# A change to a kernel

A Trainium2 kernel in raw Bass. Each change is traced through the code before it is run; then its result is given, and at the end why.

## The inputs

From the reference program:

~~~python
kernel_name = 'mk_decoder_postln_d1_seqx_r4_4f0264'
~~~

The reference program's inputs, by name, type and shape:

~~~text
x: float32 [1, 2048, 256]
ctx_1024: float32 [1, 1601, 256]
L0_attn_rotation_params: float32 [16, 16]
L0_attn_entangle_params: float32 [16, 16]
L0_xattn_Wq: float32 [256, 256]
L0_xattn_bq: float32 [256]
L0_xattn_Wk: float32 [256, 256]
L0_xattn_bk: float32 [256]
L0_xattn_Wv: float32 [256, 256]
L0_xattn_bv: float32 [256]
L0_xattn_Wo: float32 [256, 256]
L0_xattn_bo: float32 [256]
L0_ffn_weight_q: int8 [256, 256]
L0_ffn_weight_scale: float32 [256]
L0_ffn_bias: float32 [256]
~~~

## The kernel

This version passes the check below. Parts that the changes do not touch are left out, as marked.

~~~python
from contextlib import ExitStack
import math
import numpy as np
import concourse.bass as bass
from concourse import mybir
P = 128
F32 = mybir.dt.float32
BF16 = mybir.dt.bfloat16
I32 = mybir.dt.int32
ALU = mybir.AluOpType
ACT = mybir.ActivationFunctionType
AX = mybir.AxisListType
L, D, H, DH = 2048, 256, 16, 16
NT = L // P
LC = 1601
NCT = (LC + P - 1) // P
CT = D // P
ROWS = 6 * DH
KROWS = ROWS + 3
RING = 4
LOOPS = 3
UNITS = 16
AHEAD = 19
CHUNK = 512
NF = 9
EPS = 1e-5
TOPK = int(2 * math.log(L))
# ... lines 28 to 30 left out
K_PARTS = [(0, 3, 0), (48, 2, 0), (80, 1, 0)]
Q_PARTS = [(0, 1, 0), (16, 1, 0), (32, 1, 0), (48, 1, 1), (64, 1, 1), (80, 1, 2)]
LOADS = len(K_PARTS) + len(Q_PARTS)
def tables():
    f1 = np.arange(NF)
    a, b = np.arange(P), np.arange(P)
    ang = 2 * np.pi * ((a[:, None, None] * (f1[None, :, None] + 16 * b[None, None, :])) % L) / L
    c, s = np.cos(ang), np.sin(ang)
    t1 = np.stack([c, s, -s], axis=2)
    t2 = np.stack([c.transpose(2, 1, 0), s.transpose(2, 1, 0)], axis=2)
    wt = np.where((f1 == 0) | (f1 == 8), 1.0, 2.0)
    ang16 = 2 * np.pi * ((f1[:, None] * np.arange(16)[None, :]) % 16) / 16
    w16 = np.stack([np.cos(ang16), -np.sin(ang16)], 1) * wt[:, None, None] / (L * D)
    e16 = np.stack([np.cos(ang16), np.sin(ang16)], 1) * wt[:, None, None] / L
    sgn = np.where(a < 64, 1.0, -1.0)
    sel = np.zeros((P, 68))
    for g in range(4):
        sel[32 * g + np.arange(17), 17 * g + np.arange(17)] = 1
    f = np.float32
    return {
        "tab_fwd": t1.astype(f), "tab_inv": t2.astype(f),
# ... lines 52 to 59 stand in the diff
    base = (nc.sbuf_base + 31) // 32 * 32
    KB = 1024
    names = [0]
    def sb(off, shape, dt=F32):
        names[0] += 1
        return nc.alloc_sbuf_tensor_at(f"t{names[0]}", shape, dt, offset=base + off)
    O_X, O_Y, O_KV, O_KQ = 0, 16 * KB, 32 * KB, 64 * KB
    O_SP, O_P, O_OSB, O_V = 88 * KB, 120 * KB, 136 * KB, 140 * KB
    O_T1, O_T2, O_FR, O_S = 146 * KB, 160 * KB, 170 * KB, 186 * KB
    class Region:
        def __init__(self, at, end):
            self.at, self.end = at, end
        def __call__(self, shape, dt=F32):
            size = int(np.prod(shape[1:])) * {F32: 4, BF16: 2, I32: 4}[dt]
            t = sb(self.at, shape, dt)
            self.at += (size + 31) // 32 * 32
            assert base + self.at <= base + self.end, (self.at, self.end)
            return t
    xT = sb(O_Y, [P, CT, L])
# ... lines 79 to 85 stand in the diff
    y_sb = x_sb
    o_ring = [O_KQ, O_KQ + 8 * KB, O_KQ + 16 * KB, O_Y]
    k_ring = [sb(o, [P, L], BF16) for o in o_ring]
    q_ring = [sb(o + 4 * KB, [P, L], BF16) for o in o_ring]
    probs = [sb(O_P + 2 * KB * n, [P, CHUNK]) for n in range(8)]
    o_sb = [sb(O_OSB + 2 * KB * n, [P, CHUNK]) for n in range(2)]
    v_ring = [sb(O_Y + 8 * KB + 2 * KB * b, [P, NT, 32]) for b in range(RING)]
    kv = sb(O_KV, [P, NT, 2 * D])
    kvy = sb(O_SP, [P, 16, 2 * D])
    tab_fwd = sb(O_T1, [P, NF, 3, P])
    tab_inv = sb(O_T2, [P, NF, 2, P])
    mid = Region(O_FR, O_FR + 16 * KB)
    attn = [sb(O_V + KB * b, [P, NT, DH]) for b in range(RING)]
    bo_b, ws_b, fb_b = mid([P, D]), mid([P, D]), mid([P, D])
    wffn_words, wffn = mid([P, CT, 2 * D], I32), mid([P, CT, D], BF16)
    w16, e16, e16s = mid([18, 16]), mid([1, 16 * 18]), mid([1, 16 * 18])
    sign, rj, ri, hh, hf = mid([P, 2]), mid([P, NF, 4]), mid([P, NF, 2]), mid([P, NF, 4]), mid([P, NF, 3])
    u_sb, uT = mid([P, 18]), mid([18, P])
    mv, rstd, expo = mid([P, NT, 2]), mid([P, NT]), mid([P, NT])
    stats = mid([P, NT, 6])
# ... lines 106 to 113 stand in the diff
    csum, gvec, bb, extra = small([P, CT]), small([P, CT]), small([1, 1]), small([1, 1])
    assert base + O_S + 5 * KB + 700 <= 212863
    x1 = sb(O_X, [P, NT, D])
    spec = sb(O_KV, [P, NF, 5, D])
    gtab = sb(O_KV + 46 * KB, [P, NF, 2, P])
    y1 = sb(O_P, [P, 16, D])
    scr1 = sb(O_Y, [P, 16, D])
    c_row = sb(O_OSB, [1, L])
    junk = sb(O_OSB + 8 * KB, [P, 2, D])
    c2_row, e_row, w_row = (sb(O_SP + 8 * KB * n, [1, L]) for n in range(3))
    gtmp = sb(O_OSB, [P, 2, 2, P])
    c_big = sb(O_OSB, [P, 8, D])
    z = sb(O_SP, [P, NF, 2, D])
    zs = sb(O_SP + 18 * KB, [P, 30, D])
    x2 = sb(O_Y, [P, NT, D])
    x2b = sb(O_KV, [P, NT, D])
    xq = sb(O_KV + 16 * KB, [P, 4, D])
    xqc = sb(O_KV + 20 * KB, [P, 4, D])
    xqb = sb(O_KV + 24 * KB, [P, NT, D], BF16)
    xqT = sb(O_KV + 32 * KB, [P, NT, D], BF16)
    y3 = sb(O_SP, [P, NT, D])
    x3 = sb(O_X, [P, NT, D])
    ps = ctx.enter_context(nc.psum_tensor("ps", [P, 8, CHUNK], F32))
    mx_ps = [ps[:, 0:2, :], ps[:, 2:4, :]]
    ex_ps = [ps[:, 4, :], ps[:, 5, :]]
    o_ps = [ps[:, 6 + n, :] for n in range(2)]
    out_t = [ps[:, 6 + n, 0:NT * 17].rearrange("p (s c d) -> p s c d", s=4, d=17) for n in range(2)]
    mt_ps = [ps[:, 6 + n, 384:448].bitcast(BF16) for n in range(2)]
    ks = nc.dram_tensor("k_parts", [3, D, L], BF16, kind="Internal").ap()
    qs = nc.dram_tensor("q_parts", [3, D, L], BF16, kind="Internal").ap()
    sems = {}
    def S(name):
# ... lines 146 to 157 stand in the diff
    block = ctx.enter_context(nc.Block())
    def load(sp, b, h):
        for r, n, m in K_PARTS:
            sp.dma_start(k_ring[b][r:r + DH * n, :], ks[m:m + n, bass.ds(h * DH, DH), :]).then_inc(kq_loaded[b], 16)
        for r, n, m in Q_PARTS:
            sp.dma_start(q_ring[b][r:r + DH * n, :], qs[m:m + n, bass.ds(h * DH, DH), :]).then_inc(kq_loaded[b], 16)
    def rows(sp, b, h):
        sp.wait_ge(S("mT_copied"), h + 1)
# ... lines 166 to 200 stand in the diff
            h = it * RING + hb
            if more_rows:
                rows(sp, (hb + 1) % RING, h + 1)
            if more_loads:
                sp.wait_ge(S("quads_done"), (h + 1) * UNITS + 2)
                load(sp, hb % RING, h + RING)
        with sp.Fori(0, LOOPS) as it:
            for hb in range(RING):
                step(it, hb, True, True)
# ... lines 210 to 212 left out
        o_v = out.rearrange("(n p) c -> p n c", p=P)
        for n in range(4):
            sp.wait_ge(S("x3_ready"), 4 * n + 4)
            sp.dma_start(o_v[:, 4 * n:4 * n + 4, :], x3[:, 4 * n:4 * n + 4, :]).then_inc(S("stored"), 16)
        sp.wait_ge(S("stored"), 64)
# ... lines 218 to 225 stand in the diff
                    pe.matmul(ps[:, e, half * D:(half + 1) * D], wl[:, c, e * P:(e + 1) * P], wr[:, c, :],
                              start=(c == 0), stop=(c == CT - 1))
        for half, (bl, wr) in enumerate(((bkc, wqT), (bvc, wo))):
            for c in range(CT):
                pe.matmul(ps[0:1, 2, half * D:(half + 1) * D], bl[:, c:c + 1], wr[:, c, :],
                          start=(c == 0), stop=(c == CT - 1))
        for e in range(CT):
            for c in range(CT):
                pe.matmul(ps[:, 3, e:e + 1], wkT[:, c, e * P:(e + 1) * P], bqc[:, c:c + 1],
                          start=(c == 0), stop=(c == CT - 1))
# ... lines 236 to 252 stand in the diff
                k0 = half * 1024 + n * CHUNK
                last = pe.matmul(mx_ps[half][:, n, :], q_ring[b][0:ROWS, tile * P:(tile + 1) * P],
                                 k_ring[b][0:ROWS, k0:k0 + CHUNK], start=True, stop=True)
            last.then_inc(S("mx_ready"), 1)
        def turn_maxima(h, bank):
            pe.wait_ge(S("split_ready"), h + 1)
            pe.transpose(mt_ps[bank], msplit[:, :, :].rearrange("p m t -> p (m t)"), identb[:, :])\
              .then_inc(S("mT_ready"), 1)
        def exponents(b, c, j, e):
            pe.wait_ge(S("probs_ready"), e + 1)
            pe.matmul(ex_ps[c % 2], k_ring[b][0:KROWS, j * P:(j + 1) * P],
                      q_ring[b][0:KROWS, c * CHUNK:(c + 1) * CHUNK], start=True, stop=True).then_inc(S("scores_ready"), 1)
        def values(it, n):
            hb, j = n // UNITS, n % UNITS
            if j == 0:
                pe.wait_ge(S("mT_copied"), it * RING + hb + 1)
            pe.wait_ge(S("probs_ready"), (it * (RING * UNITS) + n) * 4 + 6)
            for c in range(4):
                last = pe.matmul(o_ps[hb % 2][32 * c:32 * c + 32, :], v_ring[hb % RING][:, j, :],
                                 probs[4 * (n % 2) + c][:, :], start=(j == 0), stop=(j == UNITS - 1))
            last.then_inc(S("quads_done"), 1)
        def turn_out(h, bank):
            pe.wait_ge(S("o_copied"), h + 1)
            for s in range(4):
# ... lines 277 to 303 stand in the diff
                b, h = hb % RING, it * RING + hb
                g = n + AHEAD
                mb, tile, use = g // UNITS % RING, g % UNITS, (it * (RING * UNITS) + g) * 2
                e = it * (RING * UNITS * 4) + 4 * n
                if j == 0:
                    pe.wait_ge(m_rows[b], (it + hb // RING) * 16 + 16)
                    pe.wait_ge(S("v_ready"), h + 1)
                exponents(b, 0, j, e)
                exponents(b, 1, j, e + 1)
                if n:
                    values(it, n - 1)
                exponents(b, 2, j, e + 2)
                exponents(b, 3, j, e + 3)
                if j == 1 and hb:
                    turn_out(h - 1, (hb - 1) % 2)
                if j == 13 and (hb + 1) * UNITS < end:
                    pe.wait_ge(S("attn_ready"), h)
# ... lines 321 to 327 stand in the diff
            turn_out(it * RING + count - 1, (count - 1) % 2)
        with pe.Fori(0, LOOPS) as it:
            heads(it, RING, 1 << 30)
        heads(LOOPS, H - LOOPS * RING, (H - LOOPS * RING) * UNITS)
        def forward(src, f, re, im):
# ... lines 333 to 336 left out
                pe.matmul(re, tab_fwd[:, f, 2, :], src[:, SLOT_I[f], :], start=False, stop=True)
            last = pe.matmul(im, tab_fwd[:, f, 1, :], yr, start=True, stop=not odd)
            if odd:
                last = pe.matmul(im, tab_fwd[:, f, 0, :], src[:, SLOT_I[f], :], start=False, stop=True)
            return last
# ... lines 342 to 348 stand in the diff
            forward(kvy, f, ps[:, b, :], ps[:, b + 1, :]).then_inc(S("kvf_ps"), 1)
        pe.wait_ge(S("probs_ready"), H * 64 + 2)
        pe.wait_ge(S("attn_ready"), H)
        for n, f in enumerate(F_ORDER):
            pe.wait_ge(S("y1_ready" if f % 2 else "y1_even"), 1)
# ... lines 354 to 358 left out
            forward(y1, f, ps[:, b, 0:D], ps[:, b, D:2 * D]).then_inc(S("x1f_ps"), 1)
        pe.wait_ge(S("rj_ready"), 4)
        pe.wait_ge(S("kvf_sb"), 3 * NF)
        for f in range(NF):
            o = ps[:, 0, 2 * f:2 * f + 2]
# ... lines 364 to 367 left out
        pe.transpose(ps[0:18, 1, 0:P], u_sb[:, :], ident[:, :]).then_inc(S("u_ps"), 1)
        pe.wait_ge(S("u_sb"), 2)
        for t in range(16):
            last = pe.matmul(ps[0:1, 2 + t // 4, t % 4 * P:t % 4 * P + P], w16[:, t:t + 1], uT[:, :],
# ... lines 372 to 375 left out
        for t in range(16):
            last = pe.matmul(ps[:, 0, 0:18], w_row[0:1, t * P:(t + 1) * P], e16s[0:1, 18 * t:18 * t + 18],
# ... lines 378 to 380 left out
        for f in range(NF):
            o = ps[:, 1, 2 * f:2 * f + 2]
# ... lines 383 to 386 left out
        for n, f in enumerate(F_ORDER):
# ... lines 388 to 391 left out
            o = ps[:, 2 + n % 6, 0:w]
# ... lines 393 to 402 left out
        def product(t):
# ... lines 404 to 406 left out
            for c in range(CT):
                last = pe.matmul(ps[:, 4 + t % 4, 0:D], xqT[:, t, c * P:(c + 1) * P], wffn[:, c, :],
                                 start=(c == 0), stop=(c == CT - 1))
            last.then_inc(S("ffn_ps"), 1)
        for t in range(NT):
# ... lines 412 to 414 left out
            for c in range(CT):
                last = pe.transpose(ps[:, t % 4, 64 * c:64 * (c + 1)].bitcast(BF16), xqb[:, t, c * P:(c + 1) * P],
                                    identb[:, :])
            last.then_inc(S("xqT_ps"), 1)
            if t:
                product(t - 1)
        product(NT - 1)
# ... lines 422 to 466 stand in the diff
            if r == 0:
                act.wait_ge(S("quads_done"), it * (RING * UNITS) + n + 1)
            act.activation(probs[4 * (n % 2) + r][:, :], ex_ps[r % 2], ACT.Exp).then_inc(S("probs_ready"), 1)
        def copy_out(h, bank):
            act.wait_ge(S("quads_done"), (h + 1) * UNITS + 2)
            act.activation(o_sb[bank][:, :], o_ps[bank], ACT.Copy).then_inc(S("o_copied"), 1)
        def heads(it, count, end):
            for n in range(count * UNITS):
                hb, j = n // UNITS, n % UNITS
                h = it * RING + hb
                exps(it, n, 0)
                exps(it, n, 1)
                if j == 14 and (hb + 1) * UNITS < end:
                    copy_turned(h + 1, (hb + 1) % 2, (m_rows[hb % RING], (it + hb // RING) * 16 + 16))
                exps(it, n, 2)
                exps(it, n, 3)
                if j == 0 and hb:
                    copy_out(h - 1, (hb - 1) % 2)
            copy_out(it * RING + count - 1, (count - 1) % 2)
# ... lines 486 to 491 stand in the diff
            for m in range(2):
                act.activation(spec[:, f, m:m + 3:2, :], ps[:, b + m, :].rearrange("p (a c) -> p a c", a=2), ACT.Copy)\
                   .then_inc(S("kvf_sb"), 1)
            act.activation(spec[:, f, 4, :], ps[:, b, D:2 * D], ACT.Copy, scale=-1.0).then_inc(S("kvf_sb"), 1)
        act.wait_ge(S("u_ps"), 1)
        act.activation(u_sb[:, :], ps[:, 0, 0:18], ACT.Copy).then_inc(S("u_sb"), 1)
        act.wait_ge(S("u_ps"), 2)
        act.activation(uT[:, :], ps[0:18, 1, 0:P], ACT.Copy).then_inc(S("u_sb"), 1)
        act.wait_ge(S("corr_ps"), 1)
        act.activation(c_row[0:1, :], ps[0:1, 2:6, :], ACT.Copy).then_inc(S("corr_sb"), 1)
# ... lines 502 to 504 left out
        for n, f in enumerate(F_ORDER):
            if n >= 2:
                act.wait_ge(S("g_ready"), 2 * (n - 1))
            act.activation(gtmp[:, n % 2, :, :], tab_inv[:, f, :, :], ACT.Copy, scale=hf[:, f, 0:1])\
               .then_inc(S("g_tmp"), 1)
        for n, f in enumerate(F_ORDER):
            act.wait_ge(S("z_ps"), n + 1)
            w = 1 if f in (0, 8) else 2
            act.activation(z[:, f, 0:w, :], ps[:, 2 + n % 6, 0:w * D].rearrange("p (a c) -> p a c", a=w), ACT.Copy)\
               .then_inc(S("z_sb"), 1)
        def copy_xqT(t):
            act.wait_ge(S("xqT_ps"), t + 1)
            act.activation(xqT[:, t, :], ps[:, t % 4, 0:P].bitcast(BF16), ACT.Copy).then_inc(S("xqT_sb"), 1)
        for t in range(NT):
# ... lines 519 to 521 left out
            act.activation(xq[:, t % 4, :], x2[:, t, :], ACT.Copy, bias=ROUND, scale=xinv[:, t:t + 1])\
# ... lines 523 to 528 left out
    def _(pool):
        chain = [0]
        def link(ins):
            chain[0] += 1
            ins.then_inc(S("pool_chain"), 1)
            pool.wait_ge(S("pool_chain"), chain[0])
        def tt(o, a, b, op):
# ... lines 536 to 552 stand in the diff
                pool.wait_ge(S("quads_done"), (h - RING + 1) * UNITS + 2)
            pool.tensor_copy(v_ring[h % RING][:, :, 0:DH], x_sb[:, :, h * DH:(h + 1) * DH]).then_inc(S("v_ready"), 1)
        def residual(h):
            pool.wait_ge(S("attn_ready"), h + 1)
            tt(y_sb[:, :, h * DH:(h + 1) * DH], attn[h % RING][:, :, :], x_sb[:, :, h * DH:(h + 1) * DH], ALU.add)\
                .then_inc(S("attn_used"), 1)
        def even_side(x, y, s):
            link(tt(s[:, 0:4, :], y[:, 0:4, :], y[:, 4:8, :], ALU.add))
            link(tt(s[:, 4:8, :], y[:, 0:4, :], y[:, 4:8, :], ALU.subtract))
            link(tt(s[:, 8:10, :], s[:, 0:2, :], s[:, 2:4, :], ALU.add))
            link(tt(y[:, 2:4, :], s[:, 0:2, :], s[:, 2:4, :], ALU.subtract))
            link(tt(y[:, 0, :], s[:, 8, :], s[:, 9, :], ALU.add))
            link(tt(y[:, 1, :], s[:, 8, :], s[:, 9, :], ALU.subtract))
            link(tt(s[:, 8, :], s[:, 5, :], s[:, 7, :], ALU.subtract))
# ... lines 567 to 575 stand in the diff
            yield
            even_side(x, y, s)
            link(scaled(s[:, 8:10, :], s[:, 8:10, :], R2))
            link(tt(y[:, 4, :], s[:, 4, :], s[:, 8, :], ALU.add))
            link(tt(y[:, 5, :], s[:, 4, :], s[:, 8, :], ALU.subtract))
# ... lines 581 to 608 left out
                    link(tt(y[:, o + 3, :], s[:, 8, :], s[:, 10, :], ALU.subtract))
                else:
                    link(tt(y[:, o + 1, :], s[:, 9, :], s[:, 7, :], ALU.subtract))
                    link(tt(y[:, o + 3, :], s[:, 10, :], s[:, 8, :], ALU.subtract))
                yield
# ... lines 614 to 619 stand in the diff
            residual(h)
            if h + RING < H:
                take_values(h + RING)
        for _ in work:
            pass
# ... lines 625 to 632 left out
        pool.sem_inc(S("y1_even"), 1)
# ... lines 634 to 665 left out
        pool.sem_inc(S("osum_ready"), 1)
# ... lines 667 to 676 left out
    def _(dve):
        chain = [0]
        def link(ins):
            chain[0] += 1
            ins.then_inc(S("dve_chain"), 1)
# ... lines 682 to 729 stand in the diff
            dve.tensor_tensor(msplit[:, 2, :], mrest[:, :], msplit[:, 1, :], ALU.subtract).then_inc(S("split_ready"), 1)
        def normalise(b, h, bank):
            dve.wait_ge(S("outt_ready"), h + 1)
            dve.reciprocal(recip[:, bank, :, :], out_t[bank][:, :, :, 16]).then_inc(S("recip_ready"), 1)
            dve.wait_ge(S("recip_ready"), h + 1)
            dve.wait_ge(S("attn_used"), h + 1)
            dve.tensor_tensor(attn[b][:, :, :].rearrange("p (c s) d -> p s c d", s=4), out_t[bank][:, :, :, 0:DH],
# ... lines 737 to 746 stand in the diff
                tile, h = g % UNITS, it * RING + n // UNITS
                if g < end:
                    for half in range(2):
                        reduce_max(half, tile, (it * (RING * UNITS) + g) * 2 + half)
                    if tile == UNITS - 1:
                        split(it * RING + g // UNITS)
                if n % UNITS == 2 and n > 2:
                    normalise((n // UNITS - 1) % RING, h - 1, (n // UNITS - 1) % 2)
            normalise((count - 1) % RING, it * RING + count - 1, (count - 1) % 2)
        with dve.Fori(0, LOOPS) as it:
            heads(it, RING, 1 << 30)
        heads(LOOPS, H - LOOPS * RING, (H - LOOPS * RING) * UNITS)
# ... lines 759 to 765 left out
        def norm(dst, src, t):
            return dve.tensor_scalar(dst[:, t, :], src[:, t, :], mv[:, t, 0:1], rstd[:, t:t + 1],
                                     ALU.subtract, ALU.mult)
        dve.wait_ge(S("attn_used"), H + RING)
# ... lines 770 to 782 left out
        def stt(o, a, by, b, op):
            return dve.scalar_tensor_tensor(o, a, by, b, ALU.mult, op)
# ... lines 785 to 787 left out
        for side in range(2):
# ... lines 789 to 795 left out
            dve.tensor_scalar(g0, s[:, p + 2, :], cb, None, ALU.mult)
            link(dve.tensor_scalar(g1, s[:, p + 2, :], ca, None, ALU.mult))
# ... lines 798 to 816 left out
        dve.sem_inc(S("y1_ready"), 1)
        for n, f in enumerate(F_ORDER):
            dve.wait_ge(S("x1f_ps"), n + 1)
            dve.wait_ge(S("kvf_sb"), 3 * (n + 1))
            b = 4 + n % 4
            for m in range(2):
                if n:
                    dve.wait_ge(S("prod_done"), 2 * n - 1 + m)
                dve.tensor_tensor_reduce(out=junk[:, m, :], in0=ps[:, b, m * D:(m + 1) * D], in1=spec[:, f, m, :],
# ... lines 826 to 832 stand in the diff
        dve.tensor_copy(rj[:, :, 0], ri[:, :, 0]).then_inc(S("rj_ready"), 1)
        dve.tensor_scalar(rj[:, :, 1], ri[:, :, 1], sign[:, 1:2], None, ALU.mult).then_inc(S("rj_ready"), 1)
        dve.tensor_scalar(rj[:, :, 2], ri[:, :, 1], sign[:, 0:1], None, ALU.mult).then_inc(S("rj_ready"), 1)
        dve.tensor_copy(rj[:, :, 3], ri[:, :, 0]).then_inc(S("rj_ready"), 1)
        dve.tensor_copy(wffn[:, :, :], wffn_words[:, :, 0:2 * D:2]).then_inc(S("wffn_ready"), 1)
        dve.wait_ge(S("corr_sb"), 1)
        link(dve.max(top[:, 0:8], c_row[:, :]))
        dve.tensor_scalar(nmax[:, :], top[:, 0:1], -1.0, None, ALU.mult).then_inc(S("nmax_ready"), 1)
# ... lines 841 to 845 left out
        dve.scalar_tensor_tensor(w_row[:, :], w_row[:, :], NEG, e_row[:, :], ALU.is_equal, ALU.mult,
                                 accum_out=wsum[:, :]).then_inc(S("w_ready"), 1)
        dve.wait_ge(S("w_ready"), 1)
        link(dve.reciprocal(wrec[:, :], wsum[:, :]))
        dve.tensor_scalar(e16s[:, :], e16[:, :], wrec[:, :], None, ALU.mult).then_inc(S("e16_ready"), 1)
        hp = ps[:, 0, 0:18].rearrange("p (f m) -> p f m", m=2)
        dve.wait_ge(S("h_ps"), 1)
        dve.tensor_copy(hh[:, :, 0:2], hp).then_inc(S("h_sb"), 1)
        dve.tensor_scalar(hh[:, :, 2], hp[:, :, 1], -1.0, None, ALU.mult).then_inc(S("h_sb"), 1)
        dve.tensor_copy(hh[:, :, 3], hp[:, :, 0]).then_inc(S("h_sb"), 1)
        hp2 = ps[:, 1, 0:18].rearrange("p (f m) -> p f m", m=2)
        dve.wait_ge(S("h_ps"), 2)
        dve.tensor_copy(hf[:, :, 0:2], hp2).then_inc(S("hf_sb"), 1)
        dve.tensor_scalar(hf[:, :, 2], hp2[:, :, 1], -1.0, None, ALU.mult).then_inc(S("hf_sb"), 1)
        dve.wait_ge(S("hf_sb"), 2)
        for n, f in enumerate(F_ORDER):
# ... lines 862 to 864 left out
        R = lambda f: z[:, f, 0, :]
        tt = lambda o, a, b, op: dve.tensor_tensor(o, a, b, op)
# ... lines 867 to 886 left out
        dve.tensor_scalar(v2, Q2, S1, None, ALU.mult)
        link(dve.tensor_scalar(v3, Q2, C1, None, ALU.mult))
# ... lines 889 to 910 left out
        for n in range(4):
# ... lines 912 to 916 left out
            for t in range(4 * n, 4 * n + 4):
                dve.wait_ge(S("x2_ready"), t + 1)
                last = dve.tensor_reduce(amax[:, t:t + 1], x2[:, t, :], AX.X, ALU.max, apply_absolute_value=True)
            link(last)
            g = slice(4 * n, 4 * n + 4)
            link(dve.tensor_scalar(xscale[:, g], amax[:, g], 1e-6, 1.0 / 127.0, ALU.max, ALU.mult))
# ... lines 923 to 930 left out
        def scale(t):
            dve.wait_ge(S("ffn_ps"), t + 1)
            dve.scalar_tensor_tensor(y3[:, t, :], ps[:, 4 + t % 4, 0:D], xscale[:, t:t + 1], ws_b[:, :],
                                     ALU.mult, ALU.mult).then_inc(S("y3_made"), 1)
# ... lines 935 to 949 left out
def kernel(**inputs):
    import concourse.bacc as bacc
    from concourse.bass_utils import run_bass_kernel_spmd
    a = {k: np.asarray(v) for k, v in inputs.items()}
    def cols(v):
        return np.ascontiguousarray(v.reshape(CT, P).T)
    def rows_of(v):
# ... lines 957 to 965 stand in the diff
    }
    arrays = {k: np.ascontiguousarray(v) for k, v in arrays.items()}
    nc = bacc.Bacc("TRN2", target_bir_lowering=False, num_devices=1)
    handles = {k: nc.dram_tensor(k, v.shape, mybir.dt.from_np(v.dtype), kind="ExternalInput").ap()
               for k, v in arrays.items()}
    result = nc.dram_tensor("layer_out", [L, D], F32, kind="ExternalOutput").ap()
    decoder_layer(nc, handles, result)
    r = run_bass_kernel_spmd(nc, [arrays], core_ids=[0])
    return r.results[0]["layer_out"].reshape(1, L, D)
~~~

## The check

Each version is built for the chip and then run in the instruction-level simulator with its race detector on. The run must end, and the outputs must be finite and agree with the reference within bounds. A version can fail by a data race, a semaphore race, a deadlock, NaN or inf, wrong values, a read of memory that it has not written, or a refusal by the build. The simulator fills memory that was never written with NaN and refuses most reads of bytes that still belong to an earlier tile.

## Change 1, to the kernel above

~~~diff
--- before.py
+++ after.py
@@ -52,8 +52,7 @@
         "tab_w16": np.ascontiguousarray(w16.reshape(18, 16)).astype(f),
         "tab_e16": np.ascontiguousarray(e16.transpose(2, 0, 1).reshape(1, 16 * 18)).astype(f),
         "tab_sign": np.stack([sgn, -sgn], 1).astype(f),
-        "tab_sel": sel.astype(f),
-        "tab_ident": np.eye(P).astype(f),
+        "tab_select": np.concatenate([np.eye(P), sel], 1).astype(f),
     }
 def decoder_layer(nc, A, out):
     ctx = ExitStack()
@@ -79,7 +78,10 @@
     parts = [sb(O_SP + 8 * KB * n, [P, CT, L], BF16) for n in range(6)]
     full = [sb(O_FR + 8 * KB * n, [P, L]) for n in range(2)]
     ctxT = sb(O_T1, [P, CT, LC])
-    wkT, wqT, wvT, wo = (sb(O_T2 + 2 * KB * n, [P, CT, D]) for n in range(4))
+    weights = sb(O_T2, [P, 4 * CT, D])
+    wkT, wqT, wvT, wo = (weights[:, CT * n:CT * n + CT, :] for n in range(4))
+    sum_junk = sb(O_V + 2 * KB, [P, LC], BF16)
+    bias_b = sb(O_V, [P, 2 * D])
     bias_row = sb(O_T2 + 8 * KB, [1, 2 * D])
     ab = sb(O_OSB, [P, CT, 2 * D])
     x_sb = sb(O_X, [P, NT, D])
@@ -106,8 +108,10 @@
     amax, xscale, xinv = mid([P, NT]), mid([P, NT]), mid([P, NT])
     top, wsum, wrec, nmax = mid([1, 16]), mid([1, 1]), mid([1, 1]), mid([1, 1])
     small = Region(O_S, O_S + 5 * KB + 700)
-    ident, identb, sel = small([P, P]), small([P, P], BF16), small([P, 68])
-    rotc, entc, bqc, bkc, bvc = (small([P, CT]) for _ in range(5))
+    select, identb = small([P, P + 68]), small([P, P], BF16)
+    ident, sel = select[:, 0:P], select[:, P:P + 68]
+    cols = small([P, 5 * CT])
+    rotc, entc, bqc, bkc, bvc = (cols[:, CT * n:CT * n + CT] for n in range(5))
     ones_row = small([1, P])
     mx, negm, mrest = small([P, NT, 2]), small([P, NT]), small([P, NT])
     msplit, mT, recip = small([P, 8, NT], BF16), small([3 * NT, P], BF16), small([P, 2, 4, 4])
@@ -146,12 +150,13 @@
         if name not in sems:
             sems[name] = ctx.enter_context(nc.semaphore(name))
         return sems[name]
-    COMBOS = [(0, 0), (1, 0), (0, 1), (1, 1)]
-    N_CONSTS = 6
-    N_WEIGHTS = 4
+    HALF = L // 2
+    PIECES = [(0, 0, slice(0, HALF)), (1, 0, slice(0, HALF)), (0, 0, slice(HALF, L)), (1, 0, slice(HALF, L)),
+              (0, 1, slice(0, L)), (1, 1, slice(0, L))]
+    CTX_BANKS = (4, 5, 7)
     kq_loaded = [S(f"kq_loaded{b}") for b in range(RING)]
     m_rows = [S(f"m_rows{b}") for b in range(RING)]
-    parts_out = [S(f"parts_out{n}") for n in range(4)]
+    parts_out = [S(f"parts_out{c}") for c in range(CT)]
     SLOT_R = {0: 0, 8: 1, 4: 2, 2: 4, 6: 5, 1: 8, 7: 9, 3: 10, 5: 11}
     SLOT_I = {4: 3, 2: 6, 6: 7, 1: 12, 7: 13, 3: 14, 5: 15}
     F_ORDER = [0, 8, 4, 2, 6, 1, 7, 3, 5]
@@ -166,35 +171,50 @@
         sp.dma_start(q_ring[b][ROWS:KROWS, :].rearrange("p (t i) -> p t i", i=P), mT[:, :]).then_inc(m_rows[b], 16)
     @block.sync
     def _(sp):
-        for c in range(CT):
-            sp.dma_start(xT[:, c, :], A["xT"][c * P:(c + 1) * P, :]).then_inc(S(f"xT_in{c}"), 16)
+        for n in range(2):
+            sp.dma_start(xT[:, 0, HALF * n:HALF * n + HALF], A["xT"][0:P, HALF * n:HALF * n + HALF])\
+              .then_inc(S(f"xT_in{n}"), 16)
+        sp.dma_start(weights[:, :, :], A["weights"].rearrange("(g p) n -> p g n", p=P)).then_inc(S("weights_in"), 16)
+        sp.dma_start(ctxT[:, :, :], A["ctxT"].rearrange("(c p) t -> p c t", p=P)).then_inc(S("ctx_in"), 16)
+        sp.dma_start(xT[:, 1, :], A["xT"][P:2 * P, :]).then_inc(S("xT_in2"), 16)
         x_v = A["x"].rearrange("(n p) c -> p n c", p=P)
-        for n, (kq, c) in enumerate(COMBOS):
-            dst = ks if kq else qs
-            for m in range(3):
-                if m < 2:
-                    sp.wait_ge(S(f"part{m + 1}_ready"), n + 1)
-                else:
-                    sp.wait_ge(S("part3_dve" if kq else "part3_pool"), c + 1)
-                sp.dma_start(dst[m, c * P:(c + 1) * P, :], parts[3 * kq + m][:, c, :]).then_inc(parts_out[n], 16)
-            if n == 1:
-                for i in range(2):
-                    sp.wait_ge(parts_out[i], 48)
-                for h in range(RING - 1):
-                    load(sp, h, h)
-                for i in range(4):
-                    sp.dma_start(x_sb[:, 4 * i:4 * i + 4, :], x_v[:, 4 * i:4 * i + 4, :]).then_inc(S("x_in"), 16)
-        for i in range(2, 4):
-            sp.wait_ge(parts_out[i], 48)
-        load(sp, RING - 1, RING - 1)
+        for m in range(3):
+            if m < 2:
+                sp.wait_ge(S(f"part{m + 1}_ready"), 4)
+            else:
+                sp.wait_ge(S("part3_k"), 2)
+            for r, n, first in K_PARTS:
+                if first <= m < first + n:
+                    sp.dma_start(k_ring[0][r + DH * m:r + DH * m + DH, :], parts[3 + m][0:DH, 0, :])\
+                      .then_inc(S("first_loaded"), 16)
+            if m == 2:
+                sp.wait_ge(S("part3_q"), 2)
+            for r, _, part in Q_PARTS:
+                if part == m:
+                    sp.dma_start(q_ring[0][r:r + DH, :], parts[m][0:DH, 0, :]).then_inc(S("first_loaded"), 16)
+        def send_parts(c):
+            for n in range(6):
+                dst = ks if n >= 3 else qs
+                sp.dma_start(dst[n % 3, c * P:(c + 1) * P, :], parts[n][:, c, :]).then_inc(parts_out[c], 16)
+        send_parts(0)
+        for i in range(4):
+            sp.dma_start(x_sb[:, 4 * i:4 * i + 4, :], x_v[:, 4 * i:4 * i + 4, :]).then_inc(S("x_in"), 16)
+        sp.wait_ge(parts_out[0], 96)
+        load(sp, 1, 1)
+        load(sp, 2, 2)
+        sp.wait_ge(S("full_ready"), 6)
+        load(sp, 3, 3)
+        sp.wait_ge(S("part3_late"), 2)
+        send_parts(1)
+        rows(sp, 0, 0)
+        sp.wait_ge(parts_out[1], 96)
         late = [(bo_b, "bo_b"), (ws_b, "ws_b"), (fb_b, "fb_b"), (sign, "tab_sign"), (w16, "tab_w16"), (e16, "tab_e16")]
         for t, name in late:
             sp.dma_start(t[:, :], A[name]).then_inc(S("late_in"), 16)
         sp.dma_start(wffn_words[:, :, :], A["wffnT"].bitcast(I32).rearrange("(c p) n -> p c n", p=P))\
           .then_inc(S("late_in"), 16)
-        rows(sp, 0, 0)
         sp.wait_ge(S("kv_ps"), NCT)
-        sp.wait_ge(S("csum_ready"), 1)
+        sp.wait_ge(S("csum_ready"), CT)
         sp.dma_start(tab_fwd[:, :, :, :], A["tab_fwd"]).then_inc(S("tabs_in"), 16)
         sp.dma_start(tab_inv[:, :, :, :], A["tab_inv"]).then_inc(S("tabs_in"), 16)
         def step(it, hb, more_rows, more_loads):
@@ -218,8 +238,8 @@
     @block.tensor
     def _(pe):
         pe.sem_inc(S("quads_done"), 2)
-        pe.wait_ge(S("weights_in"), 16 * N_WEIGHTS)
-        pe.wait_ge(S("consts_in"), 16 * N_CONSTS)
+        pe.wait_ge(S("weights_in"), 16)
+        pe.wait_ge(S("cols_in"), 16)
         for e in range(CT):
             for half, (wl, wr) in enumerate(((wkT, wqT), (wvT, wo))):
                 for c in range(CT):
@@ -236,17 +256,20 @@
         for c in range(CT):
             last = pe.matmul(ps[0:1, 3, 4:5], bkc[:, c:c + 1], bqc[:, c:c + 1], start=(c == 0), stop=(c == CT - 1))
         last.then_inc(S("fold_ps"), 1)
-        pe.wait_ge(S("fold_sb"), 5)
         pe.wait_ge(S("ones_set"), 1)
-        pe.wait_ge(S("ctx_in"), 16)
-        def context(t):
-            n = min(P, LC - t * P)
-            if t >= 3:
+        pe.wait_ge(S("fold_sb"), 3)
+        pe.matmul(ps[:, 6, :], ones_row[0:1, :], bias_row[0:1, :], start=True, stop=True).then_inc(S("fold_ps"), 1)
+        def context(n):
+            t, half, c = n // 4, n // 2 % 2, n % 2
+            if n == 0:
+                pe.wait_ge(S("ctx_in"), 16)
+            if n % 4 == 0 and t >= 3:
                 pe.wait_ge(S("kv_sb"), t - 2)
-            o = ps[0:n, 4 + t % 3, :]
-            for c in range(CT):
-                pe.matmul(o, ctxT[:, c, t * P:t * P + n], ab[:, c, :], start=(c == 0), stop=False)
-            pe.matmul(o, ones_row[0:1, 0:n], bias_row[0:1, :], start=False, stop=True).then_inc(S("kv_ps"), 1)
+            m = min(P, LC - t * P)
+            last = pe.matmul(ps[0:m, CTX_BANKS[t % 3], half * D:(half + 1) * D], ctxT[:, c, t * P:t * P + m],
+                             ab[:, c, half * D:(half + 1) * D], start=(c == 0), stop=(c == CT - 1))
+            if n % 4 == 3:
+                last.then_inc(S("kv_ps"), 1)
         def maxima(b, half, tile, use):
             pe.wait_ge(S("mx_free"), use + 1)
             for n in range(2):
@@ -277,27 +300,25 @@
                 last = pe.matmul(out_t[bank][:, s, :, :], o_sb[bank][:, s * P:(s + 1) * P], sel[:, :],
                                  start=True, stop=True)
             last.then_inc(S("outt_ready"), 1)
-        BEFORE = 6
-        for t in range(BEFORE):
-            context(t)
-        for g in range(AHEAD):
-            if g % UNITS == 0:
-                pe.wait_ge(kq_loaded[g // UNITS], 16 * LOADS)
-            for half in range(2):
-                maxima(g // UNITS, half, g % UNITS, 2 * g + half)
-            if g < NCT - BEFORE:
-                context(BEFORE + g)
-            if g == UNITS:
-                pe.wait_ge(S("kv_sb"), NCT)
+        done = 0
+        for use in range(2 * AHEAD):
+            g, half = use // 2, use % 2
+            if use == 0:
+                pe.wait_ge(S("first_loaded"), 16 * 12)
+                pe.wait_ge(S("fold_sb"), 5)
+            if g == UNITS and half == 0:
+                pe.wait_ge(kq_loaded[1], 16 * LOADS)
+            maxima(g // UNITS, half, g % UNITS, use)
+            while done < 4 * NCT and done * (2 * AHEAD) < (use + 1) * 4 * NCT:
+                context(done)
+                done += 1
+            if use == 2 * UNITS + 1:
+                pe.wait_ge(S("consts_in"), 32)
+                pe.wait_ge(S("fold_sb"), 6)
                 turn_maxima(0, 0)
-        pe.wait_ge(S("csum_ready"), 1)
-        pe.wait_ge(S("mT_copied"), 1)
-        for c in range(CT):
-            last = pe.matmul(ps[0:1, 7, 0:1], csum[:, c:c + 1], gvec[:, c:c + 1], start=(c == 0), stop=(c == CT - 1))
-        last.then_inc(S("fold_ps"), 1)
-        pe.wait_ge(S("fold_sb"), 6)
+        pe.wait_ge(S("kv_sb"), NCT)
         pe.wait_ge(S("v_set"), RING)
-        pe.wait_ge(S("k_ones"), 1)
+        pe.wait_ge(S("k_ones"), RING)
         def heads(it, count, end):
             for n in range(count * UNITS):
                 hb, j = n // UNITS, n % UNITS
@@ -321,7 +342,8 @@
                     turn_maxima(h + 1, (hb + 1) % 2)
                 if g < end:
                     if tile == 0:
-                        pe.wait_ge(kq_loaded[mb], (it + g // UNITS // RING) * (16 * LOADS) + 16 * LOADS)
+                        nth = it + g // UNITS // RING + (1 if mb else 0)
+                        pe.wait_ge(kq_loaded[mb], nth * (16 * LOADS))
                     maxima(mb, 0, tile, use)
                     maxima(mb, 1, tile, use + 1)
             values(it, count * UNITS - 1)
@@ -342,7 +364,13 @@
         pe.wait_ge(S("tabs_in"), 32)
         pe.wait_ge(S("kvy_ready"), 1)
         pe.wait_ge(S("mx_free"), 2 * H * UNITS + 2)
+        pe.wait_ge(S("csum_ready"), CT)
+        for c in range(CT):
+            last = pe.matmul(ps[0:1, 3, 0:1], csum[:, c:c + 1], gvec[:, c:c + 1], start=(c == 0), stop=(c == CT - 1))
+        last.then_inc(S("fold_ps"), 1)
         for n, f in enumerate(F_ORDER):
+            if n == 1:
+                pe.wait_ge(S("fold_sb"), 7)
             if n >= 2:
                 pe.wait_ge(S("kvf_sb"), 3 * (n - 1))
             b = 2 * (n % 2)
@@ -422,45 +450,52 @@
     @block.scalar
     def _(act):
         act.sem_inc(S("probs_ready"), 2)
-        for t, name in ((rotc, "rotc"), (entc, "entc")):
-            act.dma_start(t[:, :], A[name]).then_inc(S("rot_in"), 16)
-        for t, name in ((wkT, "wkT"), (wqT, "wqT"), (wvT, "wvT"), (wo, "wo")):
-            act.dma_start(t[:, :, :], A[name].rearrange("(c p) n -> p c n", p=P)).then_inc(S("weights_in"), 16)
-        consts = [(ident, "tab_ident"), (sel, "tab_sel"),
-                  (bqc, "bq"), (bkc, "bk"), (bvc, "bv")]
-        for t, name in consts:
-            act.dma_start(t[:, :], A[name]).then_inc(S("consts_in"), 16)
-        act.dma_start(ctxT[:, :, :], A["ctxT"].rearrange("(c p) t -> p c t", p=P)).then_inc(S("ctx_in"), 16)
-        act.wait_ge(S("consts_in"), 16 * (N_CONSTS - 1))
+        act.dma_start(cols[:, :], A["cols"]).then_inc(S("cols_in"), 16)
+        act.dma_start(select[:, :], A["tab_select"]).then_inc(S("consts_in"), 16)
+        def part(m, n):
+            kq, c, r = PIECES[n]
+            if m == 0:
+                act.wait_ge(S("full_ready"), n + 1)
+            elif n < 4:
+                act.wait_ge(S("rest_ready"), n + 1)
+            else:
+                act.wait_ge(S("rest_late"), n - 3)
+            act.activation(parts[3 * kq + m][:, c, r], full[kq][:, r], ACT.Copy).then_inc(S(f"part{m + 1}_ready"), 1)
+        for m in range(2):
+            for n in range(4):
+                part(m, n)
+        act.wait_ge(S("fold_ps"), 1)
+        act.activation(bias_row[0:1, :], ps[0:1, 2, :], ACT.Copy).then_inc(S("fold_sb"), 1)
+        for e in range(CT):
+            act.activation(ab[:, e, :], ps[:, e, :], ACT.Copy).then_inc(S("fold_sb"), 1)
+        act.activation(gvec[:, :], ps[:, 3, 0:2], ACT.Copy).then_inc(S("fold_sb"), 1)
+        act.activation(bb[0:1, :], ps[0:1, 3, 4:5], ACT.Copy).then_inc(S("fold_sb"), 1)
+        act.wait_ge(S("fold_ps"), 2)
+        act.activation(bias_b[:, :], ps[:, 6, :], ACT.Copy).then_inc(S("fold_sb"), 1)
+        act.wait_ge(S("consts_in"), 16)
         act.activation(identb[:, :], ident[:, :], ACT.Copy).then_inc(S("consts_in"), 16)
-        for first in (0, 2):
-            for m, made in ((0, "full_ready"), (1, "rest_ready")):
-                for n in (first, first + 1):
-                    kq, c = COMBOS[n]
-                    act.wait_ge(S(made), n + 1)
-                    act.activation(parts[3 * kq + m][:, c, :], full[n % 2][:, :], ACT.Copy)\
-                       .then_inc(S(f"part{m + 1}_ready"), 1)
-            if first == 0:
-                act.wait_ge(S("fold_ps"), 1)
-                for e in range(CT):
-                    act.activation(ab[:, e, :], ps[:, e, :], ACT.Copy).then_inc(S("fold_sb"), 1)
-                act.activation(bias_row[0:1, :], ps[0:1, 2, :], ACT.Copy).then_inc(S("fold_sb"), 1)
-                act.activation(gvec[:, :], ps[:, 3, 0:2], ACT.Copy).then_inc(S("fold_sb"), 1)
-                act.activation(bb[0:1, :], ps[0:1, 3, 4:5], ACT.Copy).then_inc(S("fold_sb"), 1)
         for t in range(NCT):
+            if t in (3, 5):
+                part((t - 3) // 2, 4)
+                part((t - 3) // 2, 5)
+            if t == 9:
+                act.wait_ge(S("ctx_in"), 16)
+                for c in range(CT):
+                    if c:
+                        act.wait_ge(S("csum_ready"), c)
+                    act.activation(sum_junk[:, :], ctxT[:, c, :], ACT.Copy, accum_out=csum[:, c:c + 1])\
+                       .then_inc(S("csum_ready"), 1)
             n = min(P, LC - t * P)
             act.wait_ge(S("kv_ps"), t + 1)
             if t == NCT - 1:
                 act.wait_ge(S("kv_zero"), 1)
-            act.activation(kv[0:n, t, :], ps[0:n, 4 + t % 3, :], ACT.Copy).then_inc(S("kv_sb"), 1)
+            act.activation(kv[0:n, t, :], ps[0:n, CTX_BANKS[t % 3], :], ACT.Copy).then_inc(S("kv_sb"), 1)
         def copy_turned(h, bank, sent):
             act.wait_ge(S("mT_ready"), h + 1)
             if sent:
                 act.wait_ge(*sent)
             act.activation(mT[:, :], mt_ps[bank][0:3 * NT, :], ACT.Copy).then_inc(S("mT_copied"), 1)
         copy_turned(0, 0, None)
-        act.wait_ge(S("fold_ps"), 2)
-        act.activation(extra[0:1, :], ps[0:1, 7, 0:1], ACT.Copy).then_inc(S("fold_sb"), 1)
         def exps(it, n, r):
             e = it * (RING * UNITS * 4) + 4 * n + r
             act.wait_ge(S("scores_ready"), e + 1)
@@ -486,6 +521,8 @@
         with act.Fori(0, LOOPS) as it:
             heads(it, RING, 1 << 30)
         heads(LOOPS, H - LOOPS * RING, (H - LOOPS * RING) * UNITS)
+        act.wait_ge(S("fold_ps"), 3)
+        act.activation(extra[0:1, :], ps[0:1, 3, 0:1], ACT.Copy).then_inc(S("fold_sb"), 1)
         for n, f in enumerate(F_ORDER):
             act.wait_ge(S("kvf_ps"), n + 1)
             b = 2 * (n % 2)
@@ -536,17 +573,29 @@
             return pool.tensor_tensor(o, a, b, op)
         def scaled(o, a, by):
             return pool.tensor_scalar(o, a, by, None, ALU.mult)
-        pool.sem_inc(S("attn_used"), RING)
         pool.memset(ones_row[:, :], 1.0).then_inc(S("ones_set"), 1)
         pool.memset(kv[:, NCT - 1:NT, :], 0.0).then_inc(S("kv_zero"), 1)
         for n in (0, 2):
-            c = COMBOS[n][1]
+            r = PIECES[n][2]
             pool.wait_ge(S("part2_ready"), n + 1)
-            tt(parts[2][:, c, :], full[n % 2][:, :], parts[1][:, c, :], ALU.subtract).then_inc(S("part3_pool"), 1)
-        pool.wait_ge(S("full_ready"), 4)
+            tt(parts[2][:, 0, r], full[0][:, r], parts[1][:, 0, r], ALU.subtract).then_inc(S("part3_q"), 1)
+        pool.wait_ge(S("part3_q"), 2)
+        link(pool.memset(k_ring[2][ROWS:KROWS, :], 1.0))
+        pool.sem_inc(S("k_ones"), 1)
+        pool.wait_ge(S("full_ready"), 6)
         for b in range(RING):
             pool.memset(v_ring[b][:, :, 16:17], 1.0)
             pool.memset(v_ring[b][:, :, 17:32], 0.0).then_inc(S("v_set"), 1)
+        for n in (4, 5):
+            kq, c, r = PIECES[n]
+            pool.wait_ge(S("part1_ready"), n + 1)
+            tt(full[kq][:, r], full[kq][:, r], parts[3 * kq][:, c, r], ALU.subtract).then_inc(S("rest_late"), 1)
+        for n in (4, 5):
+            kq, c, r = PIECES[n]
+            pool.wait_ge(S("rest_late"), n - 3)
+            pool.wait_ge(S("part2_ready"), n + 1)
+            tt(parts[3 * kq + 2][:, c, r], full[kq][:, r], parts[3 * kq + 1][:, c, r], ALU.subtract)\
+                .then_inc(S("part3_late"), 1)
         pool.wait_ge(S("x_in"), 64)
         def take_values(h):
             if h >= RING:
@@ -567,9 +616,8 @@
             link(tt(s[:, 9, :], s[:, 5, :], s[:, 7, :], ALU.add))
         def kv_dft():
             x, y, s = kv, kvy, kv
-            pool.wait_ge(S("kv_sb"), NCT)
-            for n in range(4):
-                pool.wait_ge(parts_out[n], 48)
+            for c in range(CT):
+                pool.wait_ge(parts_out[c], 96)
             link(tt(y[:, 0:8, :], x[:, 0:8, :], x[:, 8:16, :], ALU.add))
             yield
             link(tt(y[:, 8:16, :], x[:, 0:8, :], x[:, 8:16, :], ALU.subtract))
@@ -614,6 +662,15 @@
             pool.memset(expo[:, :], -0.5).then_inc(S("kvy_ready"), 1)
         for h in range(RING):
             take_values(h)
+        pool.wait_ge(S("v_ready"), RING)
+        link(pool.memset(k_ring[3][ROWS:KROWS, :], 1.0))
+        pool.sem_inc(S("k_ones"), 1)
+        pool.wait_ge(S("kv_sb"), NCT)
+        for t in range(NCT):
+            n = min(P, LC - t * P)
+            ins = tt(kv[0:n, t, :], kv[0:n, t, :], bias_b[0:n, :], ALU.add)
+        link(ins)
+        pool.sem_inc(S("attn_used"), RING)
         work = kv_dft()
         for h in range(H):
             next(work, None)
@@ -682,48 +739,41 @@
             dve.wait_ge(S("dve_chain"), chain[0])
         dve.sem_inc(S("mx_free"), 2)
         dve.memset(msplit[:, 3:8, :], 0.0)
-        for b in range(RING - 1):
-            dve.memset(k_ring[b][ROWS:KROWS, :], 1.0)
-        dve.wait_ge(S("rot_in"), 32)
-        for first in (0, 2):
-            for n in (first, first + 1):
-                kq, c = COMBOS[n]
-                dve.wait_ge(S(f"xT_in{c}"), 16)
-                if n == 2:
-                    dve.wait_ge(S("part3_pool"), 1)
-                if n == 3:
-                    dve.wait_ge(S("part3_dve"), 1)
-                col = (entc if kq else rotc)[:, c:c + 1]
-                if kq:
-                    dve.tensor_scalar(full[n % 2][:, :], xT[:, c, :], col, None, ALU.mult).then_inc(S("full_ready"), 1)
-                else:
-                    dve.tensor_scalar(full[n % 2][:, :], xT[:, c, :], col, float(DH) ** -0.5, ALU.mult, ALU.mult)\
-                       .then_inc(S("full_ready"), 1)
-            for n in (first, first + 1):
-                kq, c = COMBOS[n]
-                dve.wait_ge(S("part1_ready"), n + 1)
-                dve.wait_ge(S("full_ready"), n + 1)
-                dve.tensor_tensor(full[n % 2][:, :], full[n % 2][:, :], parts[3 * kq][:, c, :], ALU.subtract)\
-                   .then_inc(S("rest_ready"), 1)
-            n = first + 1
-            c = COMBOS[n][1]
+        for b in range(2):
+            dve.memset(k_ring[b][ROWS:KROWS, :], 1.0).then_inc(S("k_ones"), 1)
+        dve.wait_ge(S("cols_in"), 16)
+        def full_piece(n):
+            kq, c, r = PIECES[n]
+            if kq:
+                ins = dve.tensor_scalar(full[1][:, r], xT[:, c, r], entc[:, c:c + 1], None, ALU.mult)
+            else:
+                dve.wait_ge(S(f"xT_in{n // 2}"), 16)
+                ins = dve.tensor_scalar(full[0][:, r], xT[:, c, r], rotc[:, c:c + 1], float(DH) ** -0.5, ALU.mult, ALU.mult)
+            ins.then_inc(S("full_ready"), 1)
+        for n in range(4):
+            full_piece(n)
+        for n in range(4):
+            kq, _, r = PIECES[n]
+            dve.wait_ge(S("part1_ready"), n + 1)
+            dve.wait_ge(S("full_ready"), n + 1)
+            dve.tensor_tensor(full[kq][:, r], full[kq][:, r], parts[3 * kq][:, 0, r], ALU.subtract)\
+               .then_inc(S("rest_ready"), 1)
+        for n in (1, 3):
+            r = PIECES[n][2]
             dve.wait_ge(S("part2_ready"), n + 1)
             dve.wait_ge(S("rest_ready"), n + 1)
-            dve.tensor_tensor(parts[5][:, c, :], full[1][:, :], parts[4][:, c, :], ALU.subtract)\
-               .then_inc(S("part3_dve"), 1)
-        dve.memset(k_ring[RING - 1][ROWS:KROWS, :], 1.0).then_inc(S("k_ones"), 1)
-        dve.wait_ge(S("ctx_in"), 16)
-        dve.tensor_reduce(csum[:, :], ctxT[:, :, :], AX.X, ALU.add).then_inc(S("csum_ready"), 1)
+            dve.tensor_tensor(parts[5][:, 0, r], full[1][:, r], parts[4][:, 0, r], ALU.subtract).then_inc(S("part3_k"), 1)
         def reduce_max(half, tile, use):
             dve.wait_ge(S("mx_ready"), use + 1)
             dve.tensor_reduce(mx[:, tile, half:half + 1], mx_ps[half], AX.XY, ALU.max).then_inc(S("mx_free"), 1)
-        def split(h):
+        def split(h, first=False):
             def then(ins, n):
                 ins.then_inc(S("split_chain"), 1)
                 dve.wait_ge(S("split_chain"), h * 4 + n)
             dve.wait_ge(S("mx_free"), (h + 1) * (2 * UNITS) + 2)
             then(dve.tensor_reduce(negm[:, :], mx[:, :, :], AX.X, ALU.max, negate=True), 1)
-            dve.wait_ge(S("mT_ready"), h) if not (isinstance(h, int) and h == 0) else None
+            if not first:
+                dve.wait_ge(S("mT_ready"), h)
             then(dve.tensor_copy(msplit[:, 0, :], negm[:, :]), 2)
             then(dve.tensor_tensor(mrest[:, :], negm[:, :], msplit[:, 0, :], ALU.subtract), 3)
             then(dve.tensor_copy(msplit[:, 1, :], mrest[:, :]), 4)
@@ -737,10 +787,15 @@
                               recip[:, bank, :, :].unsqueeze(3).broadcast_to([P, 4, 4, DH]), ALU.mult)\
                .then_inc(S("attn_ready"), 1)
         for g in range(AHEAD):
+            if g == 3:
+                dve.wait_ge(S("part3_k"), 2)
+                dve.wait_ge(S("part3_q"), 2)
+                full_piece(4)
+                full_piece(5)
             for half in range(2):
                 reduce_max(half, g % UNITS, 2 * g + half)
             if g == UNITS - 1:
-                split(0)
+                split(0, True)
         def heads(it, count, end):
             for n in range(count * UNITS):
                 g = n + AHEAD
@@ -826,7 +881,7 @@
                                          scale=1.0, scalar=0.0, op0=ALU.mult, op1=ALU.add,
                                          accum_out=ri[:, f, m:m + 1]).then_inc(S("prod_done"), 1)
         dve.wait_ge(S("prod_done"), 2 * NF)
-        dve.wait_ge(S("fold_sb"), 6)
+        dve.wait_ge(S("fold_sb"), 7)
         link(dve.scalar_tensor_tensor(extra[:, :], bb[:, :], float(LC), extra[:, :], ALU.mult, ALU.add))
         link(dve.scalar_tensor_tensor(ri[0:1, 0, 0:1], extra[:, :], float(L), ri[0:1, 0, 0:1], ALU.mult, ALU.add))
         dve.wait_ge(S("late_in"), 16 * 7)
@@ -957,9 +1012,9 @@
         return np.ascontiguousarray(np.broadcast_to(v[None, :], (P, v.shape[0])))
     arrays = {
         "x": a["x"][0], "xT": a["x"][0].T, "ctxT": a["ctx_1024"][0].T,
-        "rotc": cols(a["L0_attn_rotation_params"].reshape(-1)), "entc": cols(a["L0_attn_entangle_params"].reshape(-1)),
-        "wkT": a["L0_xattn_Wk"].T, "wqT": a["L0_xattn_Wq"].T, "wvT": a["L0_xattn_Wv"].T, "wo": a["L0_xattn_Wo"],
-        "bq": cols(a["L0_xattn_bq"]), "bk": cols(a["L0_xattn_bk"]), "bv": cols(a["L0_xattn_bv"]),
+        "cols": np.concatenate([cols(a[n].reshape(-1)) for n in (
+            "L0_attn_rotation_params", "L0_attn_entangle_params", "L0_xattn_bq", "L0_xattn_bk", "L0_xattn_bv")], 1),
+        "weights": np.concatenate([a["L0_xattn_Wk"].T, a["L0_xattn_Wq"].T, a["L0_xattn_Wv"].T, a["L0_xattn_Wo"]], 0),
         "bo_b": rows_of(a["L0_xattn_bo"]), "ws_b": rows_of(a["L0_ffn_weight_scale"]), "fb_b": rows_of(a["L0_ffn_bias"]),
         "wffnT": a["L0_ffn_weight_q"].T.astype(np.int64),
         **tables(),
~~~

### Trace

1. The hunks, in order.
- Tables: `tab_select` joins ident and sel.
- Allocation: `weights` at O_T2, `sum_junk` at O_V+2 KB, `bias_b` at O_V, `select` and `cols` in `small`.
- Names: `PIECES`, `CTX_BANKS=(4,5,7)`, `parts_out` per c.
- Sync: split xT loads, head 0 loaded straight from `parts` (`first_loaded`), `send_parts(0/1)`, and `rows(sp,0,0)` moved before the wait on `parts_out[1]`.
- Tensor: bias matmul in bank 6, context in quarter steps, a new interleave, `kq_loaded` shifted for ring 0, csum product moved to bank 3.
- Scalar: `part`, the fold copies, csum through `accum_out`, late `extra`.
- Pool: part 3, late rests, k_ring ones, kv bias add, `attn_used` later.
- Vector: pieces, `fold_sb` 7.
- Host: `cols` and `weights` arrays.

2. Layout. `weights` is 8·256·4 = 8 KB, 160–168 KB, and `bias_row` follows at 168 KB. `bias_b` is 140–142 KB. `sum_junk` takes 3202 bytes from 142 KB and ends before 146 KB. Host rows 0–1023 map to g = 0..7, so `weights[:, CT*n:CT*n+CT, :]` gives Wk, Wq, Wv, Wo in order. Growth in `small` is negative. This closes.

3. Head 0 loads. K parts: m=0 gives three, m=1 two, m=2 one. Q parts: three, two, one. That is 12 DMAs, and PE waits `16 * 12`. Rows `r + DH * m` match `ks[m:m+n]` laid at r. Part readiness is `part1_ready` 4, `part2_ready` 4, `part3_k` 2, `part3_q` 2, all before the read. For ring 0, the first refill is head 4 at g=64: `nth` = 0+1+0 = 1, 144. Ring 1 at g=80 gives nth = 2, 288. These agree with the loads issued.

4. Pieces. Does `full_piece(4)` overwrite full[0] under a reader? It follows `part3_q` 2, and Pool's n=2 step waits `part2_ready` 3, so ACT's reads of full[0] are finished. full[1] is covered by `part3_k` 2, after `part2_ready` 4. The late in-place subtract waits `part1_ready` 5 and 6, ACT's second part waits `rest_late` 1 and 2, and Pool's last subtract waits `part2_ready` 5 and 6. The late constants overwrite full only after SP's `wait_ge(S("part3_late"), 2)`. Ordered.

5. Could the new interleave deadlock? ACT at t=3 waits `full_ready` 5, made by DVE at g=3, which needs mx_ready 6. PE reaches use 5 having issued about 9 quarters, t ≤ 2, with no kv_sb wait yet. At t=5 ACT waits `rest_late`, which Pool makes from part1_ready 5 and 6, already produced at t=3. At use=33 PE waits `consts_in` 32 (DMA 16 plus identb 16) and split 0, which DVE makes after g=15. `kq_loaded[1]` needs only `parts_out[0]`. No cycle.

6. PSUM. fold_ps 1 releases banks 0–3; `fold_sb` 5 holds maxima off them. The bias product uses bank 6, copied as fold_sb 6 before the transpose there. Context banks 4, 5, 7 are reused after `kv_sb` t−2. Half 0 has closed both c steps before half 1's start clears bits in the bank, and the Trainium skill's PSUM page says the clear leaves data alone. PE waits `kv_sb` NCT before scores use 4 and 5. The csum product in bank 3 follows the final mx_free, and n=1 waits fold_sb 7. The count is 5+1+1 = 7. Closed.

7. kv bias. `bias_b` is written at fold_sb 6, before ACT's kv copies, so Pool's `kv_sb` NCT covers it. The last tile has 1601−1536 = 65 partitions. All operands are SBUF, legal for Pool. attn[0..1] overlap `bias_b` and attn[2..3] overlap `sum_junk`; DVE writes them only after `attn_used`, now raised after the linked last add. ACT's junk writes precede kv_sb NCT. csum outputs are fp32 in separate columns, and the second pass waits `csum_ready` 1.

8. Ring rows. k_ring[0..1] ones come from DVE, [2..3] from Pool; PE waits 4 in total. k_ring[3] overlies xT c=0, and Pool writes it after full_ready 6. load(3) also waits full_ready 6. v_ring at 24–32 KB overlies xT c=1, same wait. Closed.

9. What protects the parts buffers from their later tenants? parts[4] is 88+32 = 120 KB to 128 KB; its c=1 half is 124–128 KB. parts[5] c=1 is 132–136 KB. `probs[n]` is 120+2n KB: probs[2] and probs[3] are 124–128 KB, probs[6] and probs[7] are 132–136 KB. These are exactly the source bytes of `send_parts(1)` for n=4 and n=5. parts[0..3] lie under kvy, and Pool waits both `parts_out[c]` at 96 before writing kvy.

10. Who waits for `parts_out[1]` before probs is written? SP runs `send_parts(1)`, `rows(sp, 0, 0)`, then `sp.wait_ge(parts_out[1], 96)`. ACT's first write to probs[2] is `exps(it, 0, 2)`, gated by scores_ready 3. PE's exponents are gated by m_rows[0] 16, v_ready 1, probs_ready, kv_sb, v_set and k_ones. v_ready and Pool's two k_ones come ahead of `kv_dft`, so Pool's own parts_out waits come too late to help. `quads_done` starts at 2, so `it*64+n+1` = 1 passes at once for n=0. ACT has no parts_out wait.

11. Does m_rows imply that the earlier DMAs finished? It is raised by a DMA issued after send_parts(1) on the same SP queue. The Trainium skill's DMA page states that completion is not FIFO per issuing engine, since a DMA may use fewer engines than its predecessor; it names the completion semaphore as the ordering available to an author. rows reads 48-partition mT and writes 3-partition k/q rows, while send_parts spans 128 partitions. So the queue gives no such order. Before the change, waits on parts_out[2] and [3] came before `load(RING-1)` and therefore before `rows`. That protection is gone.

12. What does order the two sides otherwise? Only part3_late before the issue, and parts_out[0] at 96, which covers the c=0 halves: probs[0], [1], [4], [5] are safe. The c=1 halves, from probs[2] on, have ACT writes unordered against DMA reads of SBUF. DRAM reads of c=1 begin at head 8, after the late SP wait, and are fine.

13. Weighing. Values, counts and progress hold in every traced place. The one open access is ACT's write of probs[2] in head 0 against send_parts(1)'s read of parts[4][:, 1, :]; no semaphore joins them, whatever the timing. A detector that credits one queue with completion order would miss it, which leaves some chance of passing. The forecast is a data race.

Verdict before the run: it fails with a data race (chance of passing: 32 in 100).

### Result

The version failed with a data race.

~~~text
RaceCondition: Single-core race (core 0)
WRITE(t27_75) without proper synchronization with prior op READ(t6_54) that updates parts_out1 to 80, but this WRITE only waited on parts_out1 >= 0. The prior op is SDMA packets on HWDGE queue of SP (qSPDynamicHW) engines 0,1,2,3,4,5,6,7,8,9,10,11,12,13,14,15 (#58 on engine 0).
Prior Instruction I-225 :  SP DMACopy out=[dt.bfloat16@k_parts_set+786432:[[2048, 128], [1, 2048]]] in=[dt.bfloat16@t6_54_set+2048:[[4096, 128], [1, 2048]]] queue=qSPDynamicHW mode=Copy oob_is_err=True cce_op=AluOpType.bypass single_packet=False ant_dge_precooked=True  update:S[parts_out1]+=16
Current Instruction I-4790 : ACT Activation wait:S[scores_ready]>=R[Activation_tmp_4787] out=[dt.float32@t27_75_set:[[512, 128], [1, 512]]] in=[dt.float32@ps_set+2048:[[4096, 128], [1, 512]], 0, 1, 0] func=ActivationFunctionType.Exp  update:S[probs_ready]++1
~~~

## Trying a fix

Steps 9 to 11 found this. `t27_75` is `probs[2]`; `t6_54`+2048 is `parts[4][:, 1, :]`, whose DMA is the fifth of `send_parts(1)`, hence 80. The repair puts the full count 96 before `rows(sp, 0, 0)`; one order then covers every `probs` buffer.

~~~diff
--- before.py
+++ after.py
@@ -207,6 +207,6 @@
         sp.wait_ge(S("part3_late"), 2)
         send_parts(1)
+        sp.wait_ge(parts_out[1], 96)
         rows(sp, 0, 0)
-        sp.wait_ge(parts_out[1], 96)
         late = [(bo_b, "bo_b"), (ws_b, "ws_b"), (fb_b, "fb_b"), (sign, "tab_sign"), (w16, "tab_w16"), (e16, "tab_e16")]
         for t, name in late:
~~~

SP now issues the row DMAs only after all six stores have landed. PE waits for `m_rows[0]` before the first exponents, and ACT waits for `scores_ready`, so probs[2], [3], [6] and [7] are all ordered behind the reads. No count changes. The stores depend only on `part3_late`, never on `m_rows`, so no cycle arises. The remaining risk is a second race hidden by the first, among the late constants or the tail. Chance of passing: 86 in 100.

The patched version passed the check.

The run confirms that the moved wait closes the race and hides no second failure; the patched version was not run on a chip. The forecast says "depend only on `part3_late`"; SP also passes `parts_out[0]` and `full_ready` before `send_parts(1)`. The patch cures the fault but gives up the overlap of the first row transfers with these stores. A wait beside `pe.wait_ge(S("k_ones"), RING)` would keep it.

## Why change 1 failed

The Trainium skill's DMA page supplies the rule: completion is not FIFO per issuing engine, and only the full semaphore count shows that a transfer is done. Within one ring a later packet's write does come after an earlier packet's read, but nothing is ordered across engines. The message shows these stores on engines 0 to 15, and the row DMA need not use all of them, so its semaphore does not show that every store has finished reading. The passing kernel waited for `parts_out[i]` at 48 for i = 2, 3 before `load(sp, RING - 1, RING - 1)` and `rows`.

A chip has the same hazard: ACT could overwrite bytes still being read, corrupting `k_parts` for heads 8–15. No run printed here shows such damage.

The trace in hindsight. Steps 9 to 11 decided it: the byte overlap, ACT's missing wait and the non-FIFO queue. The message settles step 13's doubt: the detector does not take the row transfers' semaphore on SP's queue as proof that all the stores are done. Step 5 is false where it says "PE reaches use 5 having issued about 9 quarters": before the maxima of use 5, `done * 38 < 5 * 52` allows 7; 9 holds only after them. Its no-deadlock finding survives, and the patched version's pass supports it. Step 13 is false where it says "The one open access": by steps 9 and 12, `probs[3]` against `parts[4][:, 1, :]`, and `probs[6]` and `probs[7]` against `parts[5][:, 1, :]`, are just as open, and the same wait closes them. Step 11 says that `rows` writes "k/q rows"; it writes only `q_ring`, which does not touch its argument. The other counts recompute: 12 first loads, `nth` 1 and 2, fold_sb 7, k_ones 4. The trace named no second fault, and the patched version's pass fits its closed steps on values, counts and progress. No deciding step rested on left-out lines.

To carry over. When the wait on a buffer's outgoing DMAs is moved or removed, list each later tenant of those bytes and find a full completion wait on its own dependency chain; a later DMA's semaphore on the same queue is not one where that DMA does not use all the engines of the earlier ones.
